# Graph attention over joint chains, token mixing, and an expert mixture

A Trainium2 kernel in raw Bass, and a series of changes to it. Each change is traced through the code, then its result is given.

The kernel runs 16 steps of 256 sequences, and every engine has its own program with a `Fori` loop over the steps. Each step computes three attention layers over 50 joints in 13 chunks of up to four joints, then normalises and mixes four tokens and adds eight gated experts into `Ho`. TensorE writes eight PSUM banks; ScalarE and VectorE evacuate them, GpSimd supplies differences and the power of -0.5, and DMAs bring in `X0` and the text and store `Ho`. Many SBUF views share the bytes of `R`, `X1` and `X2f` at different times of the step. Counting semaphores order the engines, with thresholds of `s * per + k` and 1 more for the names in `PRIMED`, and `link` makes VectorE wait for one of its own instructions.

## The inputs

The reference program's inputs, by name, type and shape:

~~~text
x: float32 [32, 128, 50, 3]
txt: float32 [32, 128, 128]
L0_tok_W0: float32 [3, 64]
L0_tok_as0: float32 [4, 16]
L0_tok_ad0: float32 [4, 16]
L0_tok_bg0: float32 [64]
L0_tok_R0: float32 [3, 64]
L0_tok_g0: float32 [64]
L0_tok_b0: float32 [64]
L0_tok_W1: float32 [64, 128]
L0_tok_as1: float32 [4, 32]
L0_tok_ad1: float32 [4, 32]
L0_tok_bg1: float32 [128]
L0_tok_R1: float32 [64, 128]
L0_tok_g1: float32 [128]
L0_tok_b1: float32 [128]
L0_tok_W2: float32 [128, 64]
L0_tok_as2: float32 [4, 16]
L0_tok_ad2: float32 [4, 16]
L0_tok_bg2: float32 [64]
L0_tok_R2: float32 [128, 64]
L0_tok_g2: float32 [64]
L0_tok_b2: float32 [64]
L0_tok_fpW: float32 [3200, 128]
L0_tok_fpb: float32 [128]
L0_tok_fng: float32 [128]
L0_tok_fnb: float32 [128]
L0_tok_edge_index: int32 [2, 148]
L0_attn_w_k1: float32 [128, 128]
L0_attn_w_k2: float32 [128, 128]
L0_attn_w_v1: float32 [128, 128]
L0_attn_w_v2: float32 [128, 128]
L0_attn_w_q1: float32 [128, 128]
L0_attn_w_q2: float32 [128, 128]
L0_attn_conv_k_w: float32 [128, 1, 4]
L0_attn_conv_k_b: float32 [128]
L0_attn_conv_v_w: float32 [128, 1, 4]
L0_attn_conv_v_b: float32 [128]
L0_attn_conv_q_w: float32 [128, 1, 4]
L0_attn_conv_q_b: float32 [128]
L0_attn_gate_d_w: float32 [128, 128]
L0_attn_gate_d_b: float32 [128]
L0_attn_gate_lr_w: float32 [128, 128]
L0_attn_gate_lr_b: float32 [128]
L0_attn_gate_m_w: float32 [128, 128]
L0_attn_gate_m_b: float32 [128]
L0_attn_w_out: float32 [128, 128]
L0_attn_mem_w1: float32 [256, 128]
L0_attn_mem_w2: float32 [128, 256]
L0_attn_mom1: float32 [256, 128]
L0_attn_mom2: float32 [128, 256]
L0_ffn_router_w: float32 [8, 128]
L0_ffn_w1: float32 [8, 512, 128]
L0_ffn_b1: float32 [8, 512]
L0_ffn_w2: float32 [8, 128, 512]
L0_ffn_b2: float32 [8, 128]
~~~

## The kernel

This version passes the check below. Parts that the changes do not touch are left out, as marked.

~~~python
import numpy as np
import concourse.bass as bass
from concourse import mybir
from contextlib import ExitStack
G, J, DIN = 4096, 50, 3
HEADS = 4
F0, F1, F2 = 64, 128, 64
P = 128
GH = 2
STEPS = G // (P * GH)
CJ = 4
NCH = (J + CJ - 1) // CJ
NCOL = CJ * P
JP = NCH * CJ
JS = 10
AR = 3 * JS * HEADS
NT = [NCH, GH * NCH, NCH]
T0 = [0, NCH, 3 * NCH]
TASKS = 4 * NCH
AGG = TASKS - NCH
TOK = GH * 2 * P
E, FF = 8, 512
MT = FF // P
HID = 256
VR = GH * NCH
RR = 64 + VR
NEG = -3.0e38
EPS = 1e-5
def joints(c):
    return min(CJ, J - CJ * c)
def task(l, n):
    return (n // GH, n % GH) if l == 1 else (n, None)
def build(nc, A, out):
    fp32, bf16, u32 = mybir.dt.float32, mybir.dt.bfloat16, mybir.dt.uint32
    ALU, ACT = mybir.AluOpType, mybir.ActivationFunctionType
    ctx = ExitStack()
    with ctx:
        def sb(name, shape, dt=fp32):
            return ctx.enter_context(nc.sbuf_tensor(name, shape, dt))
        def sem(name):
            return ctx.enter_context(nc.semaphore(name))
        consts = {}
        def const(name):
            consts[name] = sb("c_" + name, list(A[name].shape))[:]
            return consts[name]
# ... lines 46 to 48 left out
        def setup_const(name):
            p, n = A[name].shape
            consts[name] = X2f[0:p, setup_at[0]:setup_at[0] + n]
            setup_at[0] += n
            return consts[name]
# ... lines 54 to 67 left out
        VEC = {n: k for k, n in enumerate(["bg1", "bg2", "g0", "b0", "g1", "b1", "g2", "b2",
                                           "cb", "cw0", "cw1", "cw2", "cw3"])}
        FB1 = len(VEC)
        def v(name):
            return vec[:, VEC[name]:VEC[name] + 1]
# ... lines 73 to 87 left out
        NS = GH * (JP + 2) * 8
        R = sb("R", [P, 2 * NS + 6 * N4])
        DX = R[:, 0:2 * NCOL].rearrange("p (a n) -> p a n", a=2)
        DR = R[:, 2 * NCOL:6 * NCOL].rearrange("p (g a n) -> p g a n", g=GH, a=2)
        TA = R[:, 6 * NCOL:8 * NCOL].rearrange("p (a n) -> p a n", a=2)
        S = R[:, 0:NS].rearrange("p (a j r) -> p a j r", a=GH, r=8)
# ... lines 94 to 101 left out
        AT = sb("AT", [AR, 2, GH, 2 * CJ * P], bf16)
        NY = GH * NCH * CJ * 16
        Y = X2f[:, NCH * P:NCH * P + NY].rearrange("p (c a j r) -> p c a j r", c=NCH, a=GH, r=16)
        YT = X2f[:, 0:NCH * P]
        X1 = sb("X1", [P, (J + 1) * P])
        HS = [R[:, k * NCOL:(k + 1) * NCOL] for k in (0, 1, 4)]
        TB = sb("TB", [P, NCOL])
        def edge_scores(l):
            at = X2f[:, 2 * MT * TOK:2 * MT * TOK + 3 * N4] if l < 2 else X1[:, 0:3 * N4]
            return at.rearrange("p (k a n) -> p k a n", k=3, a=GH)
        SQ = sb("SQ", [P, 2, NCOL])
        VB = TA[0:VR, 0, :]
        RV = TB[0:VR, :]
        RM = DR[0:VR, 0, 0, 0:NCOL // 2].bitcast(bf16)
        RP = sb("RP", [RR, NCOL], bf16)
# ... lines 117 to 119 left out
        Ho = sb("Ho", [P, 4, P])
        Xn = R[:, NCOL:2 * NCOL].rearrange("p (t d) -> p t d", t=4)
        st = sb("st", [P, 4, 6])
        mv = sb("mv", [P, 4, 2])
        rs = sb("rs", [P, 4])
        XT = R[:, 0:TOK]
        Q1, QD, KN, GT = (X1[:, k * NCOL:(k + 1) * NCOL] for k in range(4))
        NR = VB[0:1, :]
        QC = sb("QC", [P, GH, 3 + 2 * P])
        QS = SQ[:, 0, :]
        MH = TA
        RT = TB[:]
        LG = sb("LG", [P, 4, 8])
        PB = sb("PB", [P, 4, 8])
        mx4 = sb("mx4", [P, 4])
        den4 = sb("den4", [P, 4])
        top = sb("top", [P, 4, 8])
        tix = sb("tix", [P, 4, 8], u32)
        tif = sb("tif", [P, 4, 8])
        gw = sb("gw", [P, 4, 2])
        gate = sb("gate", [P, 4, 8])
        gtmp = sb("gtmp", [P, 4, 8])
        HD = X2f[:, 0:2 * MT * TOK].rearrange("p (a m t) -> p a m t", a=2, m=MT)
        bank = [ctx.enter_context(nc.psum_tensor(f"bank{i}", [P, NCOL], fp32)) for i in range(8)]
        bD, bV = bank[0], bank[5]
        bA = [[bank[1], bank[2]], [bank[6], bank[7]]]
        bZ = [bank[3], bank[4]]
        names = """c_loaded setup_ps setup_sb seeded x0_in txt_in s_ps s_sb f_ok exp_ok parts_ok at_ps at_act at_dve
                   y_ok yt_ps yt_sb a_ps d_ps d_sb t_ok z_ps sq_ok v_ps zs_ok var_ok rstd_ok rp_ok r_ps tv_ok tr_ok nv_ok nr_ok nb_ps u_ok x_ok dx_ok fp_ps h_ok xt_ps xt_sb
                   q1_ps q1_sb q2_ps q2_sb cv_ok cs_ok ss_ps kn_ok mh_ps mh_sb rt_ps rt_sb o_ps ho_ok
                   lg_ps lgm_ok rexp_ok hid_ps hid_sb eo_ps acc_ok y_pad gt_ps gt_sb bo_ps gate_ok stored dve_link cs_self""".split()
        sm = {n: sem(n) for n in names}
        class Engine:
            def __init__(self, eng, s):
                self.eng, self.s = eng, s
            def wait(self, name, per, k):
                self.eng.wait_ge(sm[name], self.s * per + k + (name in PRIMED))
        PRIMED = ("y_ok", "ho_ok", "eo_ps", "d_ps", "acc_ok", "hid_sb", "t_ok", "stored")
        PER = dict(x0_in=32, txt_in=32, s_ps=2, s_sb=2, f_ok=3, exp_ok=3, parts_ok=2, at_ps=8, at_act=4, at_dve=4,
                   y_ok=1, y_pad=1, yt_ps=4, yt_sb=4, a_ps=AGG, d_ps=AGG, d_sb=AGG, t_ok=AGG, z_ps=TASKS, sq_ok=TASKS,
                   v_ps=TASKS, zs_ok=TASKS, var_ok=3, rstd_ok=3, rp_ok=3, r_ps=TASKS, tv_ok=3, tr_ok=3,
                   nv_ok=1, nr_ok=1, nb_ps=1, u_ok=TASKS, x_ok=TASKS, dx_ok=NCH, fp_ps=1, h_ok=1, xt_ps=2, xt_sb=2, q1_ps=1, q1_sb=1,
                   q2_ps=1, q2_sb=1, cv_ok=1, cs_ok=1, ss_ps=1, kn_ok=1, mh_ps=2, mh_sb=2, rt_ps=1, rt_sb=1, o_ps=1,
                   ho_ok=1, lg_ps=1, lgm_ok=1, rexp_ok=1, hid_ps=E * MT, hid_sb=E * MT, eo_ps=E, acc_ok=E,
                   stored=32)
        block = ctx.enter_context(nc.Block())
        NCONST = len(consts)
        @block.sync
        def _(sp):
            for name in PRIMED:
                sp.sem_inc(sm[name], 1)
            for name, t in consts.items():
                sp.dma_start(t, A[name]).then_inc(sm["c_loaded"], 16)
            with sp.Fori(0, STEPS) as s:
                w = Engine(sp, s)
                w.wait("y_ok", 1, 0)
                for gh in range(GH):
                    sp.dma_start(X0[:, gh, :, :], A["x"][s, gh]).then_inc(sm["x0_in"], 16)
                w.wait("ho_ok", 1, 0)
                for gh in range(GH):
                    sp.dma_start(Hf[:, 2 * gh + 1, :], A["txt"][s, gh]).then_inc(sm["txt_in"], 16)
        @block.gpsimd
        def _(pool):
            nc.gpsimd.memset(dX0[:], 0.0)
            nc.gpsimd.memset(RP[:], 0.0)
            nc.gpsimd.memset(mhalf[:], -0.5)
            nc.gpsimd.memset(Pt[:], 0.0)
            nc.gpsimd.memset(X1[:, J * P:], 0.0)
            nc.gpsimd.memset(QC[:], 0.0).then_inc(sm["seeded"], 1)
            pool.wait_ge(sm["seeded"], 1)
            pool.wait_ge(sm["setup_sb"], 2)
            with pool.Fori(0, STEPS) as s:
                w = Engine(pool, s)
                w.wait("eo_ps", E, 0)
                nc.gpsimd.tensor_tensor(carrier[:, 0:1], mhalf[:], mhalf[:], ALU.add)
                nc.gpsimd.memset(Y[:].rearrange("p c a j r -> p (c a j r)"), 1.0).then_inc(sm["y_pad"], 1)
                def rstd(l):
                    w.wait("var_ok", 3, l + 1)
                    nc.gpsimd.tensor_tensor(RV, VB, mhalf[0:VR, :].to_broadcast([VR, NCOL]), ALU.pow)\
                        .then_inc(sm["rstd_ok"], 1)
                def token_rstd(k, n):
                    w.wait("tv_ok", 3, k + 1)
                    nc.gpsimd.tensor_tensor(rs[:, 0:n], rs[:, 0:n], mhalf[:].to_broadcast([P, n]), ALU.pow)\
                        .then_inc(sm["tr_ok"], 1)
                rstd(0)
                w.wait("parts_ok", 2, 1)
                for c in range(NCH):
                    n = joints(c) * P
                    last = min(NCH - 1, (CJ * c + joints(c)) // CJ)
                    w.wait("x_ok", TASKS, last + 1)
                    if c >= 2:
                        w.wait("d_ps", AGG, GH * (c - 1))
                    else:
                        w.wait("d_ps", AGG, 0)
                    o = c * NCOL
                    nc.gpsimd.tensor_tensor(DX[:, c % 2, 0:n], X1[:, o + P:o + P + n], X1[:, o:o + n],
                                            ALU.subtract).then_inc(sm["dx_ok"], 1)
                rstd(1)
                rstd(2)
                token_rstd(0, 2)
                token_rstd(1, 4)
                w.wait("nv_ok", 1, 1)
                nc.gpsimd.tensor_tensor(NR, NR, mhalf[0:1, :].to_broadcast([1, NCOL]), ALU.pow)\
                    .then_inc(sm["nr_ok"], 1)
                token_rstd(2, 4)
        @block.tensor
        def _(pe):
            pe.wait_ge(sm["c_loaded"], 16 * NCONST)
            mm = nc.tensor.matmul
            for d in range(DIN):
                mm(bank[0][:, 8 * d:8 * d + 8], W0T[:, d:d + 1].to_broadcast([F0, P]), abd0[:], start=True, stop=True)
            mm(bank[0][:, 32:40], W1T[:], abd1[:], start=True, stop=True)
            mm(bank[0][:, 40:48], W2T[:], abd2[:], start=True, stop=True)
            mm(bank[0][:, 48:49], C1[:], v("bg1"), start=True, stop=True)
            mm(bank[0][:, 49:50], C2[:], v("bg2"), start=True, stop=True)
            mm(bank[1][:, 0:F1], W1T[:], C1[:], start=True, stop=False)
            mm(bank[1][:, 0:F1], R1T[:], C1[:], start=False, stop=True)
            mm(bank[2][:, 0:F2], W2T[:], C2[0:F2, 0:F2], start=True, stop=False)
            mm(bank[2][:, 0:F2], R2T[:], C2[0:F2, 0:F2], start=False, stop=True)
            for q in range(CJ * GH):
                last = mm(bank[3][:, F0 * q:F0 * q + F0], raw0[:, P * q:P * q + P], C2[0:F0, 0:F0], start=True, stop=True)
            last.then_inc(sm["setup_ps"], 1)
            pe.wait_ge(sm["setup_sb"], 2)
            with pe.Fori(0, STEPS) as s:
                w = Engine(pe, s)
                w.wait("y_ok", 1, 1)
                w.wait("acc_ok", E, 0)
                w.wait("hid_sb", E * MT, 0)
                for b in range(4):
                    for c in range(4 * b, min(4 * b + 4, NCH)):
                        last = nc.tensor.transpose(bank[4 + b][:, (c - 4 * b) * P:(c - 4 * b + 1) * P],
                                                   Y[:, c, :, :, :].rearrange("p a j r -> p (a j r)"), ident)
                    last.then_inc(sm["yt_ps"], 1)
                for l in range(3):
                    base, a0 = T0[l], T0[l] - NCH
                    if l == 0:
                        w.wait("yt_sb", 4, 4)
                    else:
                        w.wait("x_ok", TASKS, base)
                        for j in range(J):
                            for gh in range(GH):
                                if l == 1:
                                    lhs, rhs = X1[64 * gh:64 * gh + 64, j * P:j * P + P], A1[64 * gh:64 * gh + 64, :]
                                else:
                                    lhs, rhs = X2[:, gh, j * P:j * P + P], A2[:]
                                last = mm(bank[6 + gh][:, 8 * j:8 * j + 8], lhs, rhs, start=True, stop=True)
                        last.then_inc(sm["s_ps"], 1)
                        w.wait("parts_ok", 2, l)
                        w.wait("v_ps", TASKS, base)
                        for k in range(4):
                            sign, gh = k // 2, k % 2
                            atp = bank[k][:].bitcast(bf16)
                            for t in range(2):
                                for q in range(CJ):
                                    src = Pt[:, k * CJ + q, t, :, :].rearrange("p k n -> p (k n)")
                                    o = (t * CJ + q) * P
                                    last = nc.tensor.transpose(atp[0:AR, o:o + P], src, identb[:])
                            last.then_inc(sm["at_ps"], 1)
                        w.wait("at_act", 4, 2 * l)
                        w.wait("at_dve", 4, 2 * l)
                    def product_d(n):
                        c, gh = task(l, n)
                        k, cols = a0 + n, joints(c) * P
                        o = c * NCOL
                        if k > 0:
                            w.wait("d_sb", AGG, k)
                        if l == 1:
                            w.wait("dx_ok", NCH, c + 1)
                            mm(bD[:, 0:cols], W1[64 * gh:64 * gh + 64, :], DX[64 * gh:64 * gh + 64, c % 2, 0:cols],
                               start=True, stop=True).then_inc(sm["d_ps"], 1)
                        else:
                            mm(bD[0:64, 0:cols], W2[:], X2[:, 0, o:o + cols], start=True, stop=True)
                            mm(bD[64:128, 0:cols], W2[:], X2[:, 1, o:o + cols], start=True, stop=True)\
                                .then_inc(sm["d_ps"], 1)
                    def spread_alpha(n):
                        c, gh = task(l, n)
                        k, cols = a0 + n, joints(c) * P
                        if k >= 2:
                            w.wait("t_ok", AGG, k - 1)
                        o = (c // JS) * NCOL
                        for sign in range(2):
# ... lines 301 to 308 left out
                    def centred(n):
# ... lines 310 to 319 left out
                        elif l == 1:
                            mm(z[:, 0:cols], WR1[64 * gh:64 * gh + 64, :], X1[64 * gh:64 * gh + 64, o:o + cols],
                               start=True, stop=False)
                            w.wait("t_ok", AGG, k - NCH + 1)
                            last = mm(z[:, 0:cols], C1[:], TA[:, (k - NCH) % 2, 0:cols], start=False, stop=True)
                        else:
                            for g in range(GH):
                                mm(z[64 * g:64 * g + 64, 0:cols], WR2[:], X2[:, g, o:o + cols], start=True, stop=False,
                                   skip_group_check=True)
                            w.wait("t_ok", AGG, k - NCH + 1)
                            last = mm(z[:, 0:cols], C2[:], TA[:, (k - NCH) % 2, 0:cols], start=False, stop=True,
                                      skip_group_check=True)
                        last.then_inc(sm["z_ps"], 1)
                    def variance(n):
                        c, gh = task(l, n)
                        k, cols = base + n, joints(c) * P
                        w.wait("sq_ok", TASKS, k + 1)
                        row = c if gh is None else gh * NCH + c
                        mm(bV[0:VR, 0:cols], (V1 if l == 1 else V2)[:, VR - 1 - row:2 * VR - 1 - row], SQ[:, k % 2, 0:cols],
                           start=(n == 0), stop=(n == NT[l] - 1), skip_group_check=True).then_inc(sm["v_ps"], 1)
                    def spread_rstd(n):
                        c, gh = task(l, n)
                        k, cols = base + n, joints(c) * P
                        if n >= 4:
                            w.wait("u_ok", TASKS, k - 3)
                        sel = selr2[:, c, :] if gh is None else selr1[:, gh * NCH + c, :]
                        mm(bA[n % 2][n // 2 % 2][:, 0:cols], sel, RP[:, 0:cols], start=True, stop=True)\
                            .then_inc(sm["r_ps"], 1)
# ... lines 348 to 392 left out
                last.then_inc(sm["o_ps"], 1)
                w.wait("ho_ok", 1, 1)
                for t in range(4):
                    last = nc.tensor.transpose(bank[1][:, t * P:t * P + P], Xn[:, t, :], ident[:])
# ... lines 397 to 401 left out
                def up(e):
                    for m in range(MT):
                        k = e * MT + m
                        if k >= 4:
                            w.wait("hid_sb", E * MT, k - 3)
                        mm(bank[4 + k % 4][:], w1[:, (e * MT + m) * P:(e * MT + m + 1) * P], XT[:], start=True, stop=True)\
                            .then_inc(sm["hid_ps"], 1)
                def down(e):
                    w.wait("hid_sb", E * MT, (e + 1) * MT)
                    if e >= 2:
                        w.wait("acc_ok", E, e - 1)
                    for t in range(4):
                        b = bank[e % 2][:, t * P:t * P + P]
                        for m in range(MT):
                            last = mm(b, HD[:, e % 2, m, t * P:t * P + P], w2[:, (e * MT + m) * P:(e * MT + m + 1) * P],
                               start=(m == 0), stop=(m == MT - 1))
                    last.then_inc(sm["eo_ps"], 1)
                up(0)
                for e in range(E):
# ... lines 421 to 433 left out
        def _(act):
            A_ = nc.scalar.activation
            act.wait_ge(sm["setup_ps"], 1)
            A_(W0bd[:].rearrange("p j f -> p (j f)"), bank[3][:], ACT.Copy)
            A_(sel1[:].rearrange("p j f -> p (j f)"), sel1f[:], ACT.Copy)
# ... lines 439 to 441 left out
            A_(identb[:], ident[:], ACT.Copy).then_inc(sm["setup_sb"], 1)
            with act.Fori(0, STEPS) as s:
                w = Engine(act, s)
                for l in range(3):
                    base, a0 = T0[l], T0[l] - NCH
# ... lines 447 to 463 left out
                    def take_d(n):
                        c, gh = task(l, n)
                        k, cols = a0 + n, joints(c) * P
                        w.wait("d_ps", AGG, k + 1)
                        if l == 1:
                            if n >= 2:
                                w.wait("t_ok", AGG, k - 1)
                            A_(DR[:, gh, c % 2, 0:cols], bD[:, 0:cols], ACT.Copy).then_inc(sm["d_sb"], 1)
                        else:
                            if n >= 3:
                                w.wait("t_ok", AGG, k - 2)
                            A_(HS[c % 3][:, 0:cols], bD[:, 0:cols], ACT.Copy).then_inc(sm["d_sb"], 1)
                    def square(n):
                        c, gh = task(l, n)
                        k, cols = base + n, joints(c) * P
                        w.wait("z_ps", TASKS, k + 1)
                        if k >= 2:
                            w.wait("v_ps", TASKS, k - 1)
                        bias = bgc[:, l - 1:l] if l else 0.0
                        o = c * NCOL
                        dst = X2[:, gh, o:o + cols] if l == 1 else X1[:, o:o + cols]
                        A_(dst, bZ[k % 2][:, 0:cols], ACT.Identity, bias=bias).then_inc(sm["zs_ok"], 1)
                        A_(SQ[:, k % 2, 0:cols], bZ[k % 2][:, 0:cols], ACT.Square, bias=bias).then_inc(sm["sq_ok"], 1)
                    def gelu(n):
                        c, gh = task(l, n)
                        k, cols = base + n, joints(c) * P
                        o = c * NCOL
                        w.wait("u_ok", TASKS, k + 1)
                        dst = X2[:, gh, o:o + cols] if l == 1 else X1[:, o:o + cols]
                        A_(dst, dst, ACT.Gelu, bias=v(f"b{l}"), scale=v(f"g{l}"))\
                            .then_inc(sm["x_ok"], 1)
# ... lines 495 to 503 left out
                    for n in range(NT[l]):
                        gelu(n)
                w.wait("xt_ps", 2, 1)
                A_(XT[:], bank[1][:], ACT.Copy).then_inc(sm["xt_sb"], 1)
                w.wait("q1_ps", 1, 1)
                A_(Q1, bank[2][:], ACT.Silu).then_inc(sm["q1_sb"], 1)
                w.wait("q2_ps", 1, 1)
                A_(QC[:, :, 3:], bank[3][:].rearrange("p (b t) -> p b t", b=GH), ACT.Copy).then_inc(sm["q2_sb"], 1)
                w.wait("cv_ok", 1, 1)
                A_(QD, QD, ACT.Silu, bias=v("cb")).then_inc(sm["cs_self"], 1)
                w.wait("cs_self", 1, 1)
                A_(QS, QD, ACT.Square).then_inc(sm["cs_ok"], 1)
                for m in range(2):
                    w.wait("mh_ps", 2, m + 1)
                    A_(MH[:, m, :], bank[6 - m][:], ACT.Silu).then_inc(sm["mh_sb"], 1)
                w.wait("rt_ps", 1, 1)
                A_(RT[:], bank[7][:], ACT.Copy).then_inc(sm["rt_sb"], 1)
                w.wait("xt_ps", 2, 2)
                A_(XT[:], bank[1][:], ACT.Copy).then_inc(sm["xt_sb"], 1)
                w.wait("lgm_ok", 1, 1)
                A_(LG[:].rearrange("p t e -> p (t e)"), LG[:].rearrange("p t e -> p (t e)"), ACT.Exp)\
                    .then_inc(sm["rexp_ok"], 1)
                for k in range(E * MT):
                    e, m = k // MT, k % MT
                    if k == 2 * MT:
                        w.wait("gt_ps", 1, 1)
                        A_(GT[0:E, :], bank[3][0:E, :], ACT.Copy).then_inc(sm["gt_sb"], 1)
                    w.wait("hid_ps", E * MT, k + 1)
                    if e >= 2 and m == 0:
                        w.wait("eo_ps", E, e - 1)
                    A_(HD[:, e % 2, m, :], bank[4 + k % 4][:], ACT.Gelu,
                       bias=vec[:, FB1 + k:FB1 + k + 1]).then_inc(sm["hid_sb"], 1)
                w.wait("acc_ok", E, E)
                for gh in range(GH):
                    act.dma_start(out[s, gh].rearrange("h p d -> p h d"), Ho[:, 2 * gh:2 * gh + 2, :])\
                        .then_inc(sm["stored"], 16)
            act.wait_ge(sm["stored"], STEPS * 32 + 1)
        @block.vector
        def _(dve):
            TT, TS, STT = nc.vector.tensor_tensor, nc.vector.tensor_scalar, nc.vector.scalar_tensor_tensor
            LINKS = 142
            links = [0]
            dve.wait_ge(sm["setup_ps"], 1)
            nc.vector.tensor_copy(A0b[:].rearrange("p d r -> p (d r)"), bank[0][:, 0:24])
            nc.vector.tensor_copy(A1[:], bank[0][:, 32:40])
            nc.vector.tensor_copy(A2[:], bank[0][:, 40:48])
            nc.vector.tensor_copy(bgc[:], bank[0][:, 48:50])
            nc.vector.tensor_copy(WR1[:], bank[1][:, 0:F1])
            nc.vector.tensor_copy(WR2[:], bank[2][:, 0:F2]).then_inc(sm["setup_sb"], 1)
            dve.wait_ge(sm["setup_sb"], 2)
            dve.wait_ge(sm["seeded"], 1)
            with dve.Fori(0, STEPS) as s:
                w = Engine(dve, s)
                links[0] = 0
                def link(ins):
                    links[0] += 1
                    ins.then_inc(sm["dve_link"], 1)
                    w.wait("dve_link", LINKS, links[0])
                for l in range(3):
                    base, a0 = T0[l], T0[l] - NCH
                    if l == 0:
                        w.wait("acc_ok", E, 0)
                        w.wait("x0_in", 32, 32)
                        for gh in range(GH):
                            sg, s2 = S[:, gh, 1:J + 1, :], S2[:, gh, 1:J + 1, :]
                            for d in range(DIN):
                                xd = X0[:, gh, :, d:d + 1].to_broadcast([P, J, 8])
                                ad = A0b[:, d:d + 1, :].to_broadcast([P, J, 8])
                                if d == 0:
                                    TT(sg, xd, ad, ALU.mult)
                                else:
                                    link(TT(s2, xd, ad, ALU.mult))
                                    link(TT(sg, sg, s2, ALU.add))
                        nc.vector.tensor_tensor(dX0[:, :, 1:J, :].rearrange("p a j d -> p a (j d)"),
                                                X0[:, :, 1:J, :].rearrange("p a j d -> p a (j d)"),
                                                X0[:, :, 0:J - 1, :].rearrange("p a j d -> p a (j d)"), ALU.subtract)
                    else:
                        w.wait("s_sb", 2, l)
                    nc.vector.memset(S[:, :, 0, :], 0.0)
                    link(nc.vector.memset(S[:, :, J + 1:, :], 0.0))
                    Eb = edge_scores(l)
                    for k, (a, b) in enumerate(((1, 1), (2, 1), (0, 1))):
                        for gh in range(GH):
                            es, ed = S[:, gh, a:a + JP, 0:4], S[:, gh, b:b + JP, 4:8]
                            eo = Eb[:, k, gh, :]
                            if l == 0:
                                last = TT(eo.rearrange("p (j h) -> p j h", h=4), es, ed, ALU.add)
                            else:
                                last = TT(eo.rearrange("p (q m h) -> p q m h", q=CJ, h=4),
                                          es.rearrange("p (m q) h -> p q m h", q=CJ),
                                          ed.rearrange("p (m q) h -> p q m h", q=CJ), ALU.add)
                    link(last)
                    end = (J - 1) * 4 if l == 0 else ((J - 1) % CJ * NCH + (J - 1) // CJ) * 4
                    nc.vector.memset(Eb[:, 1, :, end:end + 4], NEG)
                    link(nc.vector.memset(Eb[:, 2, :, 0:4], NEG))
                    ef = Eb[:].rearrange("p k a n -> p (k a n)")
                    ff = Fb[:].rearrange("p k n -> p (k n)")
                    link(STT(ff, ef, 0.2, ef, ALU.mult, ALU.max))
# ... lines 602 to 609 left out
                    if l == 0:
                        w.wait("y_pad", 1, 1)
                        for gh in range(GH):
                            if gh:
                                link(last)
                            def al(k):
                                o = gh * JP * HEADS
                                return Al[:, k, o:o + J * HEADS].rearrange("p (j h) -> p j h", h=4)\
                                    .unsqueeze(3).to_broadcast([P, J, HEADS, DIN])
                            def heads(a):
                                return a.unsqueeze(2).to_broadcast([P, J, HEADS, DIN])
                            def t4(t):
                                return t[:].rearrange("p j (h d) -> p j h d", h=HEADS)
                            TT(t4(Tc), al(0), heads(dX0[:, gh, 1:J + 1, :]), ALU.mult)
                            link(TT(t4(Td), al(1), heads(dX0[:, gh, 0:J, :]), ALU.mult))
                            link(TT(Tc[:], Tc[:], Td[:], ALU.subtract))
                            link(TT(t4(Tc), t4(Tc), heads(X0[:, gh, :, :]), ALU.add))
                            for c0, c1 in ((0, NCH - 1), (NCH - 1, NCH)):
                                a, b = CJ * c0, min(CJ * c1, J)
                                w4 = (b - a) // (c1 - c0)
                                for r0, src in ((0, Tc[:, a:b, :]), (12, X0[:, gh, a:b, :])):
                                    n = src.shape[2]
                                    last = nc.vector.tensor_copy(Y[:, c0:c1, gh, 0:w4, r0:r0 + n],
                                                                 src.rearrange("p (c j) r -> p c j r", j=w4))
                        last.then_inc(sm["y_ok"], 1)
                    else:
                        def sets(fn):
                            for t, (m0, m1) in enumerate(((0, JS), (JS, NCH))):
                                last = fn(lambda k: Pt[:, :, t, k, 0:(m1 - m0) * 4],
                                          *(x.rearrange("p s (q n) -> p (s q) n", n=NCH * 4)[:, :, m0 * 4:m1 * 4]
                                            for x in (Al, Res)))
                            return last
                        link(sets(lambda part, al, re: nc.vector.tensor_copy(part(0), al)))
                        link(sets(lambda part, al, re: TT(re, al, part(0), ALU.subtract)))
                        link(sets(lambda part, al, re: nc.vector.tensor_copy(part(1), re)))
                        sets(lambda part, al, re: TT(part(2), re, part(1), ALU.subtract)).then_inc(sm["parts_ok"], 1)
                        for k in range(2):
                            w.wait("at_ps", 8, 4 * (l - 1) + k + 3)
                            nc.vector.tensor_copy(AT[:, 1, k, :], bank[2 + k][0:AR, :].bitcast(bf16))\
                                .then_inc(sm["at_dve"], 1)
                    def neighbours(n):
                        c, gh = task(l, n)
                        k, cols = a0 + n, joints(c) * P
                        slot = gh or 0
                        if l == 2:
                            w.wait("t_ok", AGG, k)
                            w.wait("d_sb", AGG, a0 + min(n + 2, NCH))
                            d, h = DR[:, 0, c % 2, :], HS[c % 3]
                            if c + 1 < NCH:
                                TT(d[:, cols - P:cols], HS[(c + 1) % 3][:, 0:P], h[:, cols - P:cols], ALU.subtract)
                            else:
                                nc.vector.memset(d[:, cols - P:cols], 0.0)
                            link(TT(d[:, 0:cols - P], h[:, P:cols], h[:, 0:cols - P], ALU.subtract))
                        else:
                            w.wait("d_sb", AGG, k + 1)
                        w.wait("a_ps", AGG, k + 1)
                        if k >= 2:
                            w.wait("z_ps", TASKS, NCH + k - 1)
                        w.wait("t_ok", AGG, k)
                        ap, am = bA[k % 2]
                        ta = TA[:, k % 2, :]
                        TT(ta[:, 0:cols], ap[:, 0:cols], DR[:, slot, c % 2, 0:cols], ALU.mult)
                        if c == 0:
                            nc.vector.memset(TB[:, 0:P], 0.0)
                        else:
                            TT(TB[:, 0:P], am[:, 0:P], DR[:, slot, (c - 1) % 2, NCOL - P:NCOL], ALU.mult)
                        link(TT(TB[:, P:cols], am[:, P:cols], DR[:, slot, c % 2, 0:cols - P], ALU.mult))
                        TT(ta[:, 0:cols], ta[:, 0:cols], TB[:, 0:cols], ALU.subtract).then_inc(sm["t_ok"], 1)
                    def normalise(n):
                        c, gh = task(l, n)
                        k, cols = base + n, joints(c) * P
                        o = c * NCOL
                        w.wait("r_ps", TASKS, k + 1)
                        dst = X2[:, gh, o:o + cols] if l == 1 else X1[:, o:o + cols]
                        TT(dst, dst, bA[n % 2][n // 2 % 2][:, 0:cols], ALU.mult).then_inc(sm["u_ok"], 1)
                    if l:
                        for n in range(NT[l]):
                            neighbours(n)
                    w.wait("v_ps", TASKS, base + NT[l])
                    TS(VB, bV[0:VR, :], EPS, None, ALU.add).then_inc(sm["var_ok"], 1)
                    w.wait("rstd_ok", 3, l + 1)
                    link(nc.vector.tensor_copy(RP[0:VR, :], RV))
                    link(TT(VB, RV, RP[0:VR, :], ALU.subtract))
                    nc.vector.tensor_copy(RP[32:32 + VR, :], VB)
                    link(nc.vector.tensor_copy(RM, VB))
                    TT(RP[64:64 + VR, :], VB, RM, ALU.subtract).then_inc(sm["rp_ok"], 1)
                    w.wait("zs_ok", TASKS, base + NT[l])
                    for n in range(NT[l]):
                        normalise(n)
                def stats(srcs, k):
                    n = len(srcs)
                    for t, src in enumerate(srcs):
                        last = nc.vector.bn_stats(st[:, t, :], src)
                    link(last)
                    nc.vector.memset(carrier[:, 1:2], 0.0)
                    for t in range(n):
                        last = nc.vector.bn_aggr(mv[:, t, :], st[:, t, :])
                    link(last)
                    TS(rs[:, 0:n], mv[:, 0:n, 1], EPS, None, ALU.add).then_inc(sm["tv_ok"], 1)
                    w.wait("tr_ok", 3, k + 1)
                w.wait("fp_ps", 1, 1)
                pose = Hf[:].rearrange("p (g h) d -> p g h d", g=GH)[:, :, 0, :]
                def row(k):
                    return rows[:, k * P:k * P + P].unsqueeze(1).to_broadcast([P, GH, P])
# ... lines 714 to 740 left out
                w.wait("o_ps", 1, 1)
                w.wait("stored", 32, 0)
                hof, hff = Ho[:].rearrange("p t d -> p (t d)"), Hf[:].rearrange("p t d -> p (t d)")
                link(TT(hof, bank[0][:], hff, ALU.add))
                stats([Ho[:, t, :] for t in range(4)], 2)
                for t in range(4):
                    last = TS(Xn[:, t, :], Ho[:, t, :], mv[:, t, 0:1], rs[:, t:t + 1], ALU.subtract, ALU.mult)
                last.then_inc(sm["ho_ok"], 1)
                w.wait("lg_ps", 1, 1)
                lg3 = bank[2][:, 0:32].rearrange("p (t e) -> p t e", t=4)
# ... lines 751 to 779 left out
                for e in range(E):
                    w.wait("eo_ps", E, e + 1)
                    if e:
                        w.wait("acc_ok", E, e)
                    for t in range(4):
                        last = STT(Ho[:, t, :], bank[e % 2][:, t * P:t * P + P], gate[:, t, e:e + 1], Ho[:, t, :],
                                   ALU.mult, ALU.add)
                    last.then_inc(sm["acc_ok"], 1)
                assert links[0] == LINKS, links[0]
def _layout(i):
# ... lines 790 to 794 left out
    o = {}
    o["x"] = a["x"].reshape(STEPS, GH, P, J, DIN)
    o["txt"] = a["txt"].reshape(STEPS, GH, P, P)
    def blocks(s, d):
        h, c = s.shape
        r = np.zeros((h, c, 2, h), f)
        for k in range(h):
            r[k, :, 0, k] = s[k]
            r[k, :, 1, k] = d[k]
        return r.reshape(h * c, 2 * h)
    def twice(x, axis=0):
        return np.concatenate([x, x], axis)
# ... lines 807 to 821 left out
    def centre(k):
        return np.eye(k, dtype=f) - f(1.0 / k)
    def twin(x):
        z = np.zeros_like(x)
        return np.block([[x, z], [z, x]])
# ... lines 827 to 858 left out
    o["iota8"] = np.broadcast_to(np.tile(np.arange(8, dtype=f), 4)[None], (P, 32))
    return {k: np.ascontiguousarray(x) for k, x in o.items()}
def kernel(**inputs):
# ... lines 862 to 866 left out
    for name, a in laid.items():
        arrays[f"in_{name}"] = a
        aps[name] = nc.dram_tensor(f"in_{name}", a.shape, mybir.dt.from_np(a.dtype), kind="ExternalInput").ap()
    out = nc.dram_tensor("out_0", (STEPS, GH, 2, P, P), mybir.dt.float32, kind="ExternalOutput").ap()
    build(nc, aps, out)
    r = _run(nc, [arrays], core_ids=[0])
    return r.results[0]["out_0"].reshape(STEPS * GH, 2 * P, P)
~~~

## The check

Each version is built for the chip and then run in the instruction-level simulator with its race detector on. The run must end, and the outputs must be finite and agree with the reference within bounds. A version can fail by a data race (a PSUM bank conflict among them), a semaphore race, a deadlock, NaN or inf, wrong values, a read of memory that it has not written, or a refusal by the build. The simulator fills memory that was never written with NaN and refuses most reads of bytes that still belong to an earlier tile.

## Change 1, to the kernel above

~~~diff
--- before.py
+++ after.py
@@ -153,8 +153,7 @@
             def __init__(self, eng, s):
                 self.eng, self.s = eng, s
             def wait(self, name, per, k):
-                self.eng.wait_ge(sm[name], self.s * per + k + (name in PRIMED))
-        PRIMED = ("y_ok", "ho_ok", "eo_ps", "d_ps", "acc_ok", "hid_sb", "t_ok", "stored")
+                self.eng.wait_ge(sm[name], self.s * per + k)
         PER = dict(x0_in=32, txt_in=32, s_ps=2, s_sb=2, f_ok=3, exp_ok=3, parts_ok=2, at_ps=8, at_act=4, at_dve=4,
                    y_ok=1, y_pad=1, yt_ps=4, yt_sb=4, a_ps=AGG, d_ps=AGG, d_sb=AGG, t_ok=AGG, z_ps=TASKS, sq_ok=TASKS,
                    v_ps=TASKS, zs_ok=TASKS, var_ok=3, rstd_ok=3, rp_ok=3, r_ps=TASKS, tv_ok=3, tr_ok=3,
@@ -166,8 +165,6 @@
         NCONST = len(consts)
         @block.sync
         def _(sp):
-            for name in PRIMED:
-                sp.sem_inc(sm[name], 1)
             for name, t in consts.items():
                 sp.dma_start(t, A[name]).then_inc(sm["c_loaded"], 16)
             with sp.Fori(0, STEPS) as s:
@@ -537,7 +534,7 @@
                 for gh in range(GH):
                     act.dma_start(out[s, gh].rearrange("h p d -> p h d"), Ho[:, 2 * gh:2 * gh + 2, :])\
                         .then_inc(sm["stored"], 16)
-            act.wait_ge(sm["stored"], STEPS * 32 + 1)
+            act.wait_ge(sm["stored"], STEPS * 32)
         @block.vector
         def _(dve):
             TT, TS, STT = nc.vector.tensor_tensor, nc.vector.tensor_scalar, nc.vector.scalar_tensor_tensor
@@ -652,7 +649,6 @@
                         k, cols = a0 + n, joints(c) * P
                         slot = gh or 0
                         if l == 2:
-                            w.wait("t_ok", AGG, k)
                             w.wait("d_sb", AGG, a0 + min(n + 2, NCH))
                             d, h = DR[:, 0, c % 2, :], HS[c % 3]
                             if c + 1 < NCH:
~~~

The change drops the initial increment of the eight `PRIMED` semaphores together with the matching one in their thresholds, and removes the `t_ok` wait that opens the `l == 2` branch of `neighbours`. Two things are to be checked: whether every wait on a formerly primed semaphore still stands for the same event, and whether writes to `DR[:, 0, c % 2, :]` follow the previous task's reads of it.

`Engine.wait` asked for `self.s * per + k + (name in PRIMED)`, and the sync engine raised each of the eight semaphores by 1 before its first DMA. The diff takes 1 from both sides, so the threshold still names the k-th completion of step s. With k = 0 in step 0 a wait asked 1 of a count of 1 and now asks 0 of a count of 0. The printed direct wait on `stored` goes from 513 to 512, which is 16 steps of two stores at 16 each. Every event is the same.

In layer 2, task n writes `DR[:, 0, c % 2, :]`. Task n-1 read the last 128 columns of that slot to fill `TB[:, 0:P]`, and then issued the linked multiply into `TB[:, P:cols]`. The PSUM page of the Trainium skill calls VectorE's queue strict FIFO, so the passed `dve_link` wait covers that read. For n = 0 the links in the layer's score code do the same. Only the closing subtraction stays open; it uses `TA` and `TB`, which the remaining `w.wait("t_ok", AGG, k)` guards.

Verdict: it passes the check.

Result: the version passed the check.

## Change 2, to the kernel above

~~~diff
--- before.py
+++ after.py
@@ -562,7 +562,6 @@
                 for l in range(3):
                     base, a0 = T0[l], T0[l] - NCH
                     if l == 0:
-                        w.wait("acc_ok", E, 0)
                         w.wait("x0_in", 32, 32)
                         for gh in range(GH):
                             sg, s2 = S[:, gh, 1:J + 1, :], S2[:, gh, 1:J + 1, :]
~~~

The change removes the vector engine's `acc_ok` wait at the top of each step, before it computes layer 0's scores. Two things are to be checked: whether the first writes to `S` and `S2` touch no bytes that the previous step's last `STT` on `Ho` still uses, and whether the earlier `eo_ps` waits place every read of `XT` in `R` before those writes.

Apart from the priming 1, `acc_ok` is raised only by VectorE's own `last.then_inc(sm["acc_ok"], 1)`, so the removed wait held VectorE for itself alone. Before its `STT`s of e = 7, VectorE has waited for the seven increments before them, so only those four `STT`s are open when the step ends. They write `Ho` and read `Ho`, `gate` and `bank[1]`. `S` is `R[:, 0:NS]`, 864 columns of another allocation. Every setup line after `Ho = sb("Ho", [P, 4, P])` is printed and none binds `S2`, so `S2` is no view of `Ho` or `gate`. The first writes share no byte with the open `STT`s.

`XT` is `R[:, 0:TOK]`, 512 columns under `S`. The 32 matmuls of `up` read it, and each raises `hid_ps`. ScalarE's Gelu k waits for `hid_ps` at k + 1 and raises `hid_sb`; `down(7)` waits for `hid_sb` at 32, and its last matmul raises `eo_ps` to 8 for the step. TensorE completes matmuls in program order, so earlier reads of `XT`, and the transposes that read `Xn` beside it, are over too. VectorE waited for that 8 before its last `STT`s, and the writes to `S` come later in its program.

Verdict: it passes the check.

Result: the version passed the check.

## Change 3, on top of change 1

~~~diff
--- before.py
+++ after.py
@@ -253,8 +253,8 @@
                         w.wait("yt_sb", 4, 4)
                     else:
                         w.wait("x_ok", TASKS, base)
-                        for j in range(J):
-                            for gh in range(GH):
+                        for gh in range(GH):
+                            for j in range(J):
                                 if l == 1:
                                     lhs, rhs = X1[64 * gh:64 * gh + 64, j * P:j * P + P], A1[64 * gh:64 * gh + 64, :]
                                 else:
@@ -649,6 +649,7 @@
                         k, cols = a0 + n, joints(c) * P
                         slot = gh or 0
                         if l == 2:
+                            w.wait("t_ok", AGG, k)
                             w.wait("d_sb", AGG, a0 + min(n + 2, NCH))
                             d, h = DR[:, 0, c % 2, :], HS[c % 3]
                             if c + 1 < NCH:
~~~

The change makes `gh` the outer and `j` the inner loop of the score matmuls, and puts back the `t_ok` wait that opens the `l == 2` branch of `neighbours`. Two things are to be checked: whether the one `s_ps` increment on `last` still covers all columns of `bank[6]` and `bank[7]`, and whether `t_ok` can reach the restored threshold from tasks already issued.

The loops issue 2 × 50 = 100 score matmuls, 50 into each bank, and the columns `8 * j:8 * j + 8` end at 400 of 512. The final call of the new order is gh = 1, j = 49, which was also the final call of the old order, so `last` names the same matmul. The PSUM page of the Trainium skill states that matmuls start and complete in program order. When `last.then_inc(sm["s_ps"], 1)` fires, both `bank[6]` and `bank[7]` hold all 400 columns. The `x_ok` wait still stands ahead of both loops.

`t_ok` rises once per `neighbours` call, on the closing subtraction. Layer 1 makes 26 calls and layer 2 makes 13, which gives the 39 of `AGG`. In layer 2, call n has k = 26 + n, and the version it starts from adds no primed 1, so the threshold is 39s + 26 + n. Exactly that many subtractions stand ahead of the wait in VectorE's own program. They are issued before the wait is reached, so none of them depends on passing it, and the count arrives.

Verdict: it passes the check.

Result: the version passed the check.

## Change 4, on top of change 1

~~~diff
--- before.py
+++ after.py
@@ -649,6 +649,7 @@
                         k, cols = a0 + n, joints(c) * P
                         slot = gh or 0
                         if l == 2:
+                            w.wait("t_ok", AGG, k)
                             w.wait("d_sb", AGG, a0 + min(n + 2, NCH))
                             d, h = DR[:, 0, c % 2, :], HS[c % 3]
                             if c + 1 < NCH:
@@ -661,7 +662,7 @@
                         w.wait("a_ps", AGG, k + 1)
                         if k >= 2:
                             w.wait("z_ps", TASKS, NCH + k - 1)
-                        w.wait("t_ok", AGG, k)
+                            w.wait("t_ok", AGG, k)
                         ap, am = bA[k % 2]
                         ta = TA[:, k % 2, :]
                         TT(ta[:, 0:cols], ap[:, 0:cols], DR[:, slot, c % 2, 0:cols], ALU.mult)
~~~

The change puts back the `t_ok` wait that opens the `l == 2` branch of `neighbours` and moves the later `t_ok` wait under `if k >= 2`. Two things are to be checked: whether at `k == 1` the `memset` of `TB[:, 0:P]` is ordered after the previous task's subtraction that reads `TB`, and whether at `k == 0` other waits order the writes to `TA` and `TB`.

Task 0 of layer 1 ends with the linked multiply into `TB[:, P:cols]`, whose `dve_link` wait is passed, and then with `TT(ta[:, 0:cols], ta[:, 0:cols], TB[:, 0:cols], ALU.subtract)`, which reads `TB` and raises only `t_ok`. Task 1 has k = 1, c = 0 and gh = 1. It waits for `d_sb` and `a_ps` at 2, and the subtraction raises neither; `take_d` and `spread_alpha` ask for `t_ok` only from n or k of 2 on. Its own `t_ok` wait is now under `if k >= 2` and is skipped. The multiply into `TA[:, 1, :]` uses other bytes, but `nc.vector.memset(TB[:, 0:P], 0.0)` then overwrites 128 columns that the subtraction reads. No semaphore lies between them, which is a race on `TB`.

At k = 0 the lost threshold was 39s, VectorE's subtractions of earlier steps. Layer 1's `link(nc.vector.memset(S[:, :, J + 1:, :], 0.0))` has since covered them on the strict FIFO queue, so this place holds.

On a chip the 512-column multiply into `TA` stands between the two `TB` accesses on that queue, so the data may well survive; the race detector requires a semaphore, and the version fails at task 1's `memset`.

Verdict: it fails with a data race.

Result: the version failed with a data race.

~~~text
RaceCondition: Single-core race (core 0)
WRITE(TB) without proper synchronization with prior op READ(TB) which is DVE instruction #102, but this WRITE is only synchronized with DVE instructions through #101.
Prior Instruction I-3152 : DVE TensorTensor wait:S[dve_link]>=R[DVE_tmp_3149] out=[dt.float32@R_set+3072:[[4224, 128], [1, 512]]] in=[dt.float32@R_set+3072:[[4224, 128], [1, 512]], dt.float32@TB_set:[[512, 128], [1, 512]]] op=AluOpType.subtract  update:S[t_ok]++1
Current Instruction I-3158 : DVE Memset out=[dt.float32@TB_set:[[512, 128], [1, 128]]] mode=Const constant=0 
~~~
